# A change to a kernel

A Trainium2 kernel in raw Bass. Each change is traced through the code before it is run; then its result is given, and at the end why.

## The inputs

From the reference program:

~~~python
kernel_name = 'mk_conv_preact_d2_conv_nhwc256_80073b'
_drawn_inputs = setup_inputs
def setup_inputs(seed: int = 0):
    np.random.seed(seed)
    _w = jnp.asarray
    def _rec_inputs():
        import jax
        import jax.numpy as jnp
        _gk = jax.random.key(seed)
        x = -0.000125 + 0.9999 * jax.random.normal(jax.random.fold_in(_gk, 1), (8, 128, 128, 256), jnp.float32)
        return x
    x = _rec_inputs()
    def _L0_conv_setup():
        import jax, jax.numpy as jnp
        import numpy as np
        B, H, W, C = (8, 128, 128, 256)
        key = jax.random.key(seed)
        k1, k2 = jax.random.split(key)
        x = jax.random.normal(k1, (B, H, W, C), dtype=jnp.float32)
        gamma = jax.random.normal(k2, (), dtype=jnp.float32)
        return {'x': x, 'gamma': gamma}
    _L0_conv_all = _L0_conv_setup()
    _L0_conv_in = {k: v for k, v in _L0_conv_all.items() if k in ('gamma', )}
    del _L0_conv_all
    def _L1_conv_setup():
        import jax, jax.numpy as jnp
        import numpy as np
        B, H, W, C = (32, 64, 64, 256)
        CROP = 48
        ITER_N = 5
        def _conv2d_same(y, w, b):
            out = jax.lax.conv_general_dilated(y, w, window_strides=(1, 1), padding='SAME', dimension_numbers=('NHWC', 'HWIO', 'NHWC'))
            return out + b
        key = jax.random.key(seed)
        k0, k1, k2 = jax.random.split(key, 3)
        x = jax.random.normal(k0, (B, H, W, C), dtype=jnp.float32)
        w1 = jax.random.normal(k1, (3, 3, C, C), dtype=jnp.float32) * 0.02
        b1 = jnp.zeros((C,), dtype=jnp.float32)
        w2 = jax.random.normal(k2, (3, 3, C, C), dtype=jnp.float32) * 0.02
        b2 = jnp.zeros((C,), dtype=jnp.float32)
        return {'x': x, 'w1': w1, 'b1': b1, 'w2': w2, 'b2': b2}
    _L1_conv_all = _L1_conv_setup()
    _L1_conv_in = {k: v for k, v in _L1_conv_all.items() if k in ('w1', 'b1', 'w2', 'b2', )}
    del _L1_conv_all
    return {
        "x": x,
        "L0_conv_gamma": _L0_conv_in["gamma"],
        "L1_conv_w1": _L1_conv_in["w1"],
        "L1_conv_b1": _L1_conv_in["b1"],
        "L1_conv_w2": _L1_conv_in["w2"],
        "L1_conv_b2": _L1_conv_in["b2"],
    }
def setup_inputs(seed=0):
    import zlib
    import numpy as np
    out = dict(_drawn_inputs(seed))
    spreads = {'L1_conv_b1': (0.0, 0.8), 'L1_conv_b2': (0.0, 0.3)}
    factors = {'L1_conv_w1': 200.0, 'L1_conv_w2': 8.0}
    for name, (base, spread) in spreads.items():
        noise = np.random.default_rng([zlib.crc32(name.encode()), seed]).standard_normal(out[name].shape)
        drawn = base * np.exp(spread * noise) if base else spread * noise
        out[name] = jnp.asarray(drawn.astype(out[name].dtype))
    for name, factor in factors.items():
        out[name] = (out[name] * factor).astype(out[name].dtype)
    return out
~~~

## The kernel

This version passes the check below. Parts that the changes do not touch are left out, as marked.

~~~python
import concourse.bass as bass
from concourse import mybir
from contextlib import ExitStack
f32 = mybir.dt.float32
f16 = mybir.dt.float16
ALU = mybir.AluOpType
ACT = mybir.ActivationFunctionType
AX = mybir.AxisListType
B, H, W_, C = 8, 128, 128, 256
N = H * W_
P = 128
KB = C // P
GN = C // 32
CROP = 48
CR0 = (H - CROP) // 2
M = CROP * CROP
NJ = M // C
NS_ITER = 5
EPS = 1e-5
CT = 8
CHUNKS = N // (P * CT)
AG = 4
XA = 4
CYC_A = CHUNKS // XA
GPC = XA * CT // AG
AG_PER_CHUNK = CT // AG
HL = 4
H_AHEAD, L_AHEAD = HL - 1, HL - 2
POOL_ALONE, POOL_BESIDE = (0, 1, 3, 4, 6), (0, 1, 2, 3, 4, 5, 6, 7)
DVE_ALONE, DVE_BESIDE = (tuple(q for q in range(GPC) if q not in pool) for pool in (POOL_ALONE, POOL_BESIDE))
XC = 4
CG = CT // 2
FIRST_LOADS = (3, 5, 7, 9)
CROP_LOADS = (11, 13)
GRAN = CHUNKS * CG
GCYC = XC * CG
TB = 2
HT = 4
OB = 2
AHEAD = 2
CW = 2 * CROP
CTILES = M // CW
UPX = 3 * CW
UNITS = M // UPX
UROWS = UPX // NJ
CROPMM = [(jj, m) for jj in range((NJ + 1) // 2) for m in range(KB)]
FIRST = [("gram", 0), ("sums", 2), ("assemble", 1), ("mirror", 1)] + [("crop", 1)] * UNITS + [
    ("means", 1), ("stats", 2), ("rows", 1), ("outer", 1), ("scores", 1), ("maxima", 1), ("exp", 1), ("softmax", 1), ("scale", 1),
    ("matrix", 1), ("split", 1), ("weights", 3), ("squares", 3), ("stats1", 3)] + [("crop_product", 1)] * len(CROPMM) + [
    ("cov", 2)]
FIRST[0] = ("gram", GRAN - sum(c for _, c in FIRST))
SECOND = [("cov_assemble", 1), ("cov_mirror", 1), ("trace", 2), ("normal", 1)] + [("zy", 1), ("tyz", 1)] * (NS_ITER - 2) + [
    ("zv", 2), ("w1", 1), ("alpha", 2), ("gate", 0)]
NAMES = [name for name, _ in FIRST + SECOND]
STEADY = [(c, 0) for _, c in FIRST] + [(0, a) for _, a in SECOND]
A_IN_STEADY = sum(a for _, a in STEADY)
assert A_IN_STEADY % GPC == 0, A_IN_STEADY
A_AT = {"crop": 4, "means": 1, "rows": 1, "maxima": 1, "softmax": 1, "weights": 2, "squares": 1, "stats1": 1,
        "crop_product": 4, "cov": 1, "cov_assemble": 1, "cov_mirror": 1, "trace": 1, "normal": 1,
        "zy": 3, "tyz": 3, "zv": 2, "w1": 1, "alpha": 1, "gate": 1}
def spread(totals):
    plan = []
    for i, name in enumerate(NAMES):
        n, seen, total = NAMES.count(name), NAMES[:i].count(name), totals.get(name, 0)
        plan.append(total * (seen + 1) // n - total * seen // n)
    return plan
OPENING = [(0, a) for a in spread(A_AT)]
assert sum(a for _, a in OPENING) == CYC_A * GPC
LAST = [1] * (len(SECOND) - 1) + [0]
CLOSING = [(c - sum(LAST) * (name == "gram"), 0) for name, c in FIRST] + [(c, 0) for c in LAST]
assert all(min(counts) >= 0 for counts in STEADY + CLOSING)
DVE_LINKS = 45
A_CYCLES_BESIDE = A_IN_STEADY // GPC
def adds_before(b, alone, beside):
    steady = A_CYCLES_BESIDE * beside + (CYC_A - A_CYCLES_BESIDE) * alone + 1
    first_two = CYC_A * (alone + beside) + 2
    if isinstance(b, int) and b < 2:
        return b * (CYC_A * alone + 1)
    return b * steady + (first_two - 2 * steady)
def adds_in_cycle(b, i, alone, beside):
    before = adds_before(b, alone, beside) + i * alone
    return before if isinstance(b, int) and b == 0 else before + A_CYCLES_BESIDE * (beside - alone)
def gsums_before(i, j=0):
    n = sum(1 if jj == 0 else min(2, NJ - 2 * jj) for jj, _ in CROPMM[:i])
    return n + j
def filling(plan, c_step, a_step, a_ahead=0):
    at = [0, 0, 0]
    def a_run(g):
        if g + a_ahead < CYC_A * GPC:
            a_step(g + a_ahead)
    def fill(stage):
        assert NAMES[at[0]] == stage, (NAMES[at[0]], stage)
        for kind, step in ((0, c_step), (1, a_run)):
            for _ in range(plan[at[0]][kind]):
                step(at[1 + kind])
                at[1 + kind] += 1
        at[0] += 1
        if at[2] == 0 and at[0] + 1 < len(plan) and plan[at[0] + 1][1] and not any(a for _, a in plan[:at[0] + 1]):
            for first in range(a_ahead):
                a_step(first)
    return fill
def build(nc, x, gamma, w1, b1, w2, b2, out):
    x_chunks = x.rearrange("b h w c -> (b h w) c").rearrange("(n p t) c -> n p (t c)", p=P, t=CT)
    out_chunks = out.rearrange("b h w c -> (b h w) c").rearrange("(n p t) c -> n p (t c)", p=P, t=CT)
    x_crop = x[:, CR0:CR0 + CROP, CR0:CR0 + CROP, :].rearrange("b (t r) w c -> b r w t c", r=2)
    tap = [w[1, 1, :, :].rearrange("(k p) n -> p k n", p=P) for w in (w1, w2)]
    ctx = ExitStack()
    with ctx:
        def sb(name, shape, dt=f32):
            return ctx.enter_context(nc.sbuf_tensor(name, shape, dt))
        def sem(name):
            return ctx.enter_context(nc.semaphore(name))
        xa = sb("xa", [P, XA, CT * C])
        hl = sb("hl", [P, HL, AG, 2 * C], f16)
        accp = sb("accp", [P, AG * C])
        accd = sb("accd", [P, AG * C])
        xc = sb("xc", [P, XC, CT * C])
        hT = sb("hT", [P, HT, 2, 2, P], f16)
        lT = sb("lT", [P, HT, 2, 2, P], f16)
        ob = sb("ob", [P, OB, CT * C])
        wf = sb("wf", [P, KB, 2, C], f16)
        beta = sb("beta", [P, C])
        gsum = sb("gsum", [P, KB, C])
        xcr = sb("xcr", [CW, CTILES, C])
        xcT = sb("xcT", [P, KB, 2, M], f16)
        ghl = sb("ghl", [P, KB, NJ, 2, C], f16)
        g32 = sb("g32", [P, 2, 2 * C])
        Sx = sb("Sx", [P, KB, C + 2])
        S, rhs2 = Sx[:, :, 0:C], Sx[:, :, C:C + 2]
        Cm = sb("Cm", [P, KB, C])
        V = sb("V", [P, KB, C])
        Wm = sb("Wm", [P, KB, C])
        wsp = sb("wsp", [P, KB, 2, C], f16)
        prod = sb("prod", [P, KB, C])
        e0 = prod[:, :, :].rearrange("p k c -> p (k c)")
        YZ = sb("YZ", [P, KB, 2, C])
        e1 = YZ[:, 0, :, :].rearrange("p a c -> p (a c)")[:, 0:3 * P]
        Tm = V
        dg = g32[:, :, :].rearrange("p a (n c) -> p (a n) c", c=P)[:, 0:3 * KB, :].rearrange("p (n k) c -> p n k c", k=KB)
        ident = sb("ident", [P, P])
        i15 = sb("i15", [P, KB, C])
        onesf = sb("onesf", [P, P])
        zero16 = sb("zero16", [P, 2 * C], f16)
# ... lines 144 to 179 left out
        def bank(name):
            return ctx.enter_context(nc.psum_tensor(name, [P, 512], f32))
        P0, P1, MA, MB = bank("P0"), bank("P1"), bank("MA"), bank("MB")
        TP = [bank(f"TP{i}") for i in range(TB)]
        OP = [bank(f"OP{i}") for i in range(TB)]
        def cov_banks(a_of, c_of):
            return (P0, P1) if c_of is not None else (TP[0], TP[1])
        const_in = sem("const_in")
        const_ok = sem("const_ok")
# ... lines 189 to 205 left out
        e = {n: sem("e_" + n) for n in (
            "gram e0 e1 tdone s01 mirror acc sbc st gst ve r dg rows means expo den wsp_h wsp wdone wT_ps wT proj "
            "st1 gst1 ve1 r1 nb1 cov e0c e1c tdonec s01c mirrorc td sc trps tr sq z0 y0ps y0 "
            "v1 zvps y0c w1ps z2 ez ab dg2 rows2 wfh wf crop_free").split()}
        block = ctx.enter_context(nc.Block())
        @block.sync
        def _(sp):
            def load_a(n4, g, first=False):
                if not first:
                    free = sp.snap(n4 * 2 + 2 * (g + 1))
                    sp.wait_ge(l_done, free)
                    sp.wait_ge(xa_free_pool, free)
                sp.dma_start(xa[:, g % XA, :], x_chunks[n4 + g]).then_inc(xa_in[g % XA], 16)
            def load_cycles(b, lo, hi):
                with sp.Fori(lo, hi) as i:
                    n4 = sp.snap(b * CHUNKS + i * XA)
                    for s in range(XA):
                        load_a(n4, s)
            def load_crop(b, r):
                if not isinstance(b, int) or b > 0:
                    sp.wait_ge(e["crop_free"], b)
                sp.dma_start(xcr[r * CROP:(r + 1) * CROP, :, :], x_crop[b, r]).then_inc(crop_in, 16)
            def load_c(b, c):
                sp.wait_ge(t_done, b * GRAN + (c + 1) * CG)
                sp.dma_start(xc[:, c % XC, :], x_chunks[b * CHUNKS + c]).then_inc(xc_in[c % XC], 16)
            def store(b, c):
                complete = sp.snap(b * (GRAN // 2) + ((c + 1) * CG // 2 + 1))
                sp.wait_ge(even_done, complete)
                sp.wait_ge(odd_done, complete)
                sp.dma_start(out_chunks[b * CHUNKS + c], ob[:, c % OB, :]).then_inc(stored[c % OB], 16)
# ... lines 236 to 244 left out
            load_a(0, 3, first=True)
            load_cycles(0, 1, CYC_A)
            for r in range(2):
                load_crop(0, r)
            load_cycles(1, 0, 1)
            for r in range(2):
                load_crop(1, r)
            load_cycles(1, 1, CYC_A)
            for c in range(XC):
                load_c(0, c)
            with sp.Fori(1, B - 1) as b:
# ... lines 256 to 265 left out
                for s in range(XA):
                    load_a(ba * CHUNKS + 2 * XA, s)
                    load_c(b, s)
                load_cycles(ba, 3, CYC_A)
            for b in (B - 2, B - 1):
                for c in range(CHUNKS):
# ... lines 272 to 279 left out
        def _(pool):
# ... lines 281 to 296 left out
            pool.sem_inc(odd_done, 1)
            def add_group(before, b64, g, sums):
                cyc, q = divmod(g, GPC)
                if q not in sums:
                    return
                k, s = sums.index(q), q // 2
                done = cyc * len(sums) + k + 1
                pool.wait_ge(xa_in[s], b64 + 16 * (cyc + 1))
                pool.wait_ge(accp_done, before + done)
                grp_x = xa[:, s, (q % 2) * AG * C:(q % 2 + 1) * AG * C]
                nc.gpsimd.tensor_tensor(accp[:, :], accp[:, :], grp_x, ALU.add).then_inc(accp_done, 1)
                if k + 1 == len(sums) or sums[k + 1] // 2 != s:
                    pool.wait_ge(accp_done, before + (done + 1))
                    pool.sem_inc(xa_free_pool, AG_PER_CHUNK)
            def cycles(b, lo, hi):
                with pool.Fori(lo, hi) as i:
                    before = pool.snap(adds_in_cycle(b, i, len(POOL_ALONE), len(POOL_BESIDE)))
                    b64 = pool.snap(b * (CYC_A * 16) + i * 16)
                    for q in range(GPC):
                        add_group(before, b64, q, POOL_ALONE)
            def add_beta(h0, g):
                if g % 2 == 0:
                    return
                c, i = divmod(g, CG)
                pool.wait_ge(copied, h0 + (g // 2 + 2))
                dst = ob[:, c % OB, 2 * i * C:(2 * i + 2) * C].rearrange("p (t c) -> p t c", t=2)
                nc.gpsimd.tensor_tensor(dst, dst, beta[:, :].rearrange("p (a c) -> p a c", a=1).broadcast_to([P, 2, C]),
                                        ALU.add).then_inc(odd_done, 1)
            def pass_c(b):
                pool.wait_ge(e["ab"], b + 1)
                with pool.Fori(0, GRAN // GCYC) as i:
                    h0 = pool.snap(b * (GRAN // 2) + i * (GCYC // 2))
                    for g in range(GCYC):
                        add_beta(h0, g)
            def middle(b, n1, plan, c_of=None, a_of=None):
                if c_of is not None:
                    pool.wait_ge(e["ab"], b)
                    h0 = pool.snap(c_of * (GRAN // 2))
                bcm = pool.snap(b * len(CROPMM))
                if a_of is not None:
                    before = pool.snap(adds_before(a_of, len(POOL_ALONE), len(POOL_BESIDE)))
                    b64 = pool.snap(a_of * (CYC_A * 16))
                fill = filling(plan, lambda g: add_beta(h0, g), lambda g: add_group(before, b64, g, POOL_BESIDE))
                for stage in ["gram", "sums", "assemble", "mirror"] + ["crop"] * UNITS:
                    fill(stage)
                pool.wait_ge(e["ve"], n1)
                nc.gpsimd.tensor_tensor(cc[:, 0, :], ve[:, :], nhalf[:, :], ALU.pow).then_inc(e["r"], 1)
                for stage in NAMES[NAMES.index("means"):NAMES.index("squares")]:
                    fill(stage)
                pool.wait_ge(e["ve1"], n1)
                nc.gpsimd.tensor_tensor(r1[:, :], ve[:, :], nhalf[:, :], ALU.pow).then_inc(e["r1"], 1)
                fill("squares")
                fill("stats1")
                for i, (jj, m) in enumerate(CROPMM):
                    pool.wait_ge(g32_done, bcm + (i + 1))
                    gs = gsum[:, m, :]
                    for j in range(min(2, NJ - 2 * jj)):
                        src = g32[:, i % 2, j * C:(j + 1) * C]
                        if jj == 0 and j == 0:
                            nc.gpsimd.tensor_tensor(gs, src, g32[:, i % 2, C:2 * C], ALU.add).then_inc(gs_done, 1)
                        elif jj:
                            pool.wait_ge(gs_done, b * (2 * (NJ - 1)) + gsums_before(i, j))
                            nc.gpsimd.tensor_tensor(gs, gs, src, ALU.add).then_inc(gs_done, 1)
                    fill("crop_product")
                fill("cov")
                fill("cov_assemble")
                fill("cov_mirror")
                pool.wait_ge(e["tr"], n1)
                nc.gpsimd.tensor_tensor(sq[:, :], tr[:, :], half[:, :], ALU.pow).then_inc(e["sq"], 1)
                for stage in NAMES[NAMES.index("trace"):]:
                    fill(stage)
            cycles(0, 0, CYC_A)
            middle(0, 1, OPENING, a_of=1)
            with pool.Fori(1, B - 1) as b:
                ba = pool.snap(b + 1)
                middle(b, ba, STEADY, c_of=pool.snap(b - 1), a_of=ba)
                cycles(ba, A_CYCLES_BESIDE, CYC_A)
            middle(B - 1, B, CLOSING, c_of=B - 2)
            pass_c(B - 1)
        @block.scalar
        def _(act):
            act.sem_inc(gh_done, 2)
            act.sem_inc(copied, 1)
            def split_group(b32, b64, g):
                cyc, q = divmod(g, GPC)
                s = q // 2
                act.wait_ge(xa_in[s], b64 + 16 * (cyc + 1))
                act.wait_ge(hl_free, b32 + (g + 1))
                src = xa[:, s, (q % 2) * AG * C:(q % 2 + 1) * AG * C].rearrange("p (t c) -> p t c", t=AG)
                nc.scalar.activation(hl[:, q % HL, :, 0:C], src, ACT.Copy).then_inc(h_done, 1)
            def cycles(b, lo, hi, ahead):
                def cycle(i, end):
                    b32 = act.snap(b * (CYC_A * GPC) + i * GPC)
                    b64 = act.snap(b * (CYC_A * 16) + i * 16)
                    for q in range(ahead, end):
                        split_group(b32, b64, q)
                with act.Fori(lo, hi - 1) as i:
                    cycle(i, GPC + ahead)
                cycle(hi - 1, GPC)
            def split_t(g0, g):
                act.wait_ge(t_done, g0 + (g + 1 + GCYC))
                act.wait_ge(o_done, g0 + (g + 1))
                nc.scalar.activation(hT[:, g % HT].rearrange("p k t c -> p (k t c)"), TP[g % TB][:, :],
                                     ACT.Copy).then_inc(hT_done, 1)
            def evacuate(g0, s16, g):
                if g % 2 == 0:
                    return
                c, i = divmod(g, CG)
                if i == 1:
                    act.wait_ge(stored[c % OB], s16 + 16 * (c // OB + 1))
                act.wait_ge(o_done, g0 + (g + 1 + HT))
                nc.scalar.activation(ob[:, c % OB, 2 * i * C:(2 * i + 2) * C], OP[g % TB][:, :],
                                     ACT.Copy).then_inc(copied, 1)
            def pass_c(b):
# ... lines 411 to 421 left out
                for g in range(GCYC):
                    if g + AHEAD < GCYC:
                        split_t(g0, g + AHEAD)
                    evacuate(g0, s16, g)
            def middle(b, n1, plan, c_of=None, a_of=None):
                b16 = act.snap(b * 2 * UNITS)
                bcm = act.snap(b * len(CROPMM))
                bns = act.snap(b * (NS_ITER - 2))
                if a_of is not None:
                    b32 = act.snap(a_of * (CYC_A * GPC))
                    b64 = act.snap(a_of * (CYC_A * 16))
                if c_of is not None:
                    g0 = act.snap(c_of * GRAN)
                    s16 = act.snap(c_of * (CHUNKS // OB * 16))
                    for g in range(AHEAD):
                        split_t(g0, g)
                def c_step(g):
                    if g + AHEAD < GRAN:
                        split_t(g0, g + AHEAD)
                    evacuate(g0, s16, g)
                filler = filling(plan, c_step, lambda g: split_group(b32, b64, g), H_AHEAD)
                act.wait_ge(e["gram"], n1)
                if c_of is not None:
                    act.wait_ge(e["ab"], b)
                nc.scalar.activation(e0[:, :], P0[:, :], ACT.Copy).then_inc(e["e0"], 1)
                filler("gram")
                filler("sums")
                filler("assemble")
                act.wait_ge(e["mirror"], n1)
                nc.scalar.activation(S[:, 1, 0:P], MB[:, 384:512], ACT.Copy).then_inc(e["s01"], 1)
                filler("mirror")
                for u in range(UNITS):
                    for k in range(KB):
                        act.wait_ge(crop_t, b16 + (2 * u + k + 1))
                        nc.scalar.activation(
                            xcT[:, k, 0, :].rearrange("p (j c) -> p j c", j=NJ)[:, :, u * UROWS:(u + 1) * UROWS],
                            (MA, MB)[k][:, 0:UPX].rearrange("p (c j) -> p j c", j=NJ), ACT.Copy).then_inc(crop_h, 1)
                    filler("crop")
                for stage in ("means", "stats", "rows", "outer", "scores", "maxima"):
                    filler(stage)
                act.wait_ge(e["expo"], n1)
# ... lines 463 to 465 left out
                last.then_inc(e["den"], 1)
                for stage in ("exp", "softmax", "scale", "matrix"):
                    filler(stage)
                act.wait_ge(e["wdone"], n1)
                nc.scalar.activation(wsp[:, :, 0, :], Wm[:, :, :], ACT.Copy).then_inc(e["wsp_h"], 1)
                filler("split")
                act.wait_ge(e["wT_ps"], n1)
                nc.scalar.activation(prod[:, :, :].rearrange("p k c -> p (k c)"), cov_banks(a_of, c_of)[1][:, :],
                                     ACT.Copy).then_inc(e["wT"], 1)
                filler("weights")
                filler("squares")
                filler("stats1")
                act.wait_ge(e["nb1"], n1)
                for i, (jj, m) in enumerate(CROPMM):
                    n = min(2, NJ - 2 * jj) * C
                    act.wait_ge(cm_done, bcm + (i + 1))
                    act.wait_ge(ghl_done, bcm + (i + 1))
                    if i >= 2:
                        act.wait_ge(gs_done, b * (2 * (NJ - 1)) + gsums_before(i - 1))
                    nc.scalar.activation(g32[:, i % 2, 0:n], (MA, MB)[m][:, 0:n], ACT.Identity,
                                         bias=nb1[:, m:m + 1], scale=r1[:, m:m + 1]).then_inc(g32_done, 1)
                    nc.scalar.activation(ghl[:, m, 2 * jj:2 * jj + n // C, 0, :],
                                         (MA, MB)[m][:, 0:n].rearrange("p (j c) -> p j c", c=C), ACT.Identity,
                                         bias=nb1[:, m:m + 1], scale=r1[:, m:m + 1]).then_inc(gh_done, 1)
                    filler("crop_product")
                act.wait_ge(e["cov"], n1)
                nc.scalar.activation(e0[:, :], cov_banks(a_of, c_of)[0][:, :], ACT.Copy).then_inc(e["e0c"], 1)
                filler("cov")
                filler("cov_assemble")
                act.wait_ge(e["mirrorc"], n1)
                nc.scalar.activation(S[:, 1, 0:P], MB[:, 384:512], ACT.Copy).then_inc(e["s01c"], 1)
                filler("cov_mirror")
                filler("trace")
                act.wait_ge(e["y0ps"], n1)
                nc.scalar.activation(YZ[:, :, 0, :], MA[:, :].rearrange("p (k c) -> p k c", k=KB),
                                     ACT.Copy).then_inc(e["y0"], 1)
                filler("normal")
                for i in range(NS_ITER - 2):
                    filler("zy")
                    act.wait_ge(tyz_done, bns + (i + 1))
                    nc.scalar.activation(YZ[:, 0].rearrange("p a c -> p (a c)"), MA[:, :], ACT.Copy).then_inc(yz_act, 1)
                    filler("tyz")
                filler("zv")
                act.wait_ge(e["z2"], n1)
                nc.scalar.activation(ez[:, :], z2[:, :], ACT.Exp, scale=-1.0).then_inc(e["ez"], 1)
                filler("w1")
                filler("alpha")
                act.wait_ge(e["wfh"], n1)
                act.wait_ge(o_done, b * GRAN + HT)
                nc.scalar.activation(wf[:, :, 0, :], prod[:, :, :], ACT.Copy).then_inc(e["wf"], 1)
                filler("gate")
            cycles(0, 0, CYC_A, 0)
            act.wait_ge(w2_ps, 1)
            nc.scalar.activation(gam[:, :], MA[:, 0:1], ACT.Copy).then_inc(w2_ok, 1)
            nc.scalar.activation(w2r[:, :, :].rearrange("p k c -> p (k c)"), MB[:, :], ACT.Copy).then_inc(w2_ok, 1)
            middle(0, 1, OPENING, a_of=1)
            with act.Fori(1, B - 1) as b:
                ba = act.snap(b + 1)
                middle(b, ba, STEADY, c_of=act.snap(b - 1), a_of=ba)
                cycles(ba, A_CYCLES_BESIDE, CYC_A, H_AHEAD)
            middle(B - 1, B, CLOSING, c_of=B - 2)
            pass_c(B - 1)
        @block.vector
        def _(dve):
# ... lines 530 to 543 left out
            def clear_sums():
                nc.vector.memset(accp[:, :], 0.0).then_inc(accp_done, 1)
                nc.vector.memset(accd[:, :], 0.0).then_inc(accd_done, 1)
            def split_group(b32, b64, before, g, sums):
                cyc, q = divmod(g, GPC)
                s = q // 2
                done = cyc * len(sums) + sum(z < q for z in sums) + 1
                grp_x = xa[:, s, (q % 2) * AG * C:(q % 2 + 1) * AG * C]
                if q in sums:
                    dve.wait_ge(xa_in[s], b64 + 16 * (cyc + 1))
                    dve.wait_ge(accd_done, before + done)
                    nc.vector.tensor_tensor(accd[:, :], accd[:, :], grp_x, ALU.add).then_inc(accd_done, 1)
                dve.wait_ge(h_done, b32 + (g + 1))
                nc.vector.tensor_tensor(hl[:, q % HL, :, C:2 * C], grp_x.rearrange("p (t c) -> p t c", t=AG),
                                        hl[:, q % HL, :, 0:C], ALU.subtract).then_inc(l_done, 1)
            def cycles(b, lo, hi, ahead):
                def cycle(i, end):
                    b32 = dve.snap(b * (CYC_A * GPC) + i * GPC)
                    b64 = dve.snap(b * (CYC_A * 16) + i * 16)
                    before = dve.snap(adds_in_cycle(b, i, len(DVE_ALONE), len(DVE_BESIDE)))
                    for q in range(ahead, end):
                        split_group(b32, b64, before, q, DVE_ALONE)
                with dve.Fori(lo, hi - 1) as i:
                    cycle(i, GPC + ahead)
                cycle(hi - 1, GPC)
            def split_t(g0, g):
                dve.wait_ge(hT_done, g0 + (g + 1))
                sub = nc.vector.tensor_tensor(lT[:, g % HT].rearrange("p k t c -> p (k t c)"), TP[g % TB][:, :],
                                              hT[:, g % HT].rearrange("p k t c -> p (k t c)"), ALU.subtract)
                sub.then_inc(lT_done, 1)
            def evacuate(g0, s16, g):
                if g % 2:
                    return
                c, i = divmod(g, CG)
                if i == 0:
                    dve.wait_ge(stored[c % OB], s16 + 16 * (c // OB + 1))
                dve.wait_ge(o_done, g0 + (g + 1 + HT))
                dst = ob[:, c % OB, 2 * i * C:(2 * i + 2) * C].rearrange("p (t c) -> p t c", t=2)
                nc.vector.tensor_tensor(dst, OP[g % TB][:, :].rearrange("p (t c) -> p t c", t=2),
                                        beta[:, :].rearrange("p (a c) -> p a c", a=1).broadcast_to([P, 2, C]),
                                        ALU.add).then_inc(even_done, 1)
            def pass_c(b):
# ... lines 586 to 597 left out
                for g in range(GCYC):
                    if g + AHEAD < GCYC:
                        split_t(g0, g + AHEAD)
                    evacuate(g0, s16, g)
            def middle(b, n1, plan, c_of=None, a_of=None):
                if a_of is not None:
                    b32 = dve.snap(a_of * (CYC_A * GPC))
                    b64 = dve.snap(a_of * (CYC_A * 16))
                    before = dve.snap(adds_before(a_of, len(DVE_ALONE), len(DVE_BESIDE)))
                    before_alone = dve.snap(adds_in_cycle(a_of, 0, len(DVE_ALONE), len(DVE_BESIDE)))
                if c_of is not None:
                    dve.wait_ge(e["ab"], b)
                    g0 = dve.snap(c_of * GRAN)
# ... lines 611 to 613 left out
                def c_step(g):
                    if g + AHEAD < GRAN:
                        split_t(g0, g + AHEAD)
                    evacuate(g0, s16, g)
                def a_step(g):
                    if g < sum(a for _, a in plan):
                        split_group(b32, b64, before, g, DVE_BESIDE)
                    else:
                        split_group(b32, b64, before_alone, g, DVE_ALONE)
                filler = filling(plan, c_step, a_step, L_AHEAD)
                b16 = dve.snap(b * 2 * UNITS)
                bcm = dve.snap(b * len(CROPMM))
                bns = dve.snap(b * (NS_ITER - 2))
                b0 = dve.snap(b * DVE_LINKS)
                links = [0]
                def link(ins):
                    links[0] += 1
                    ins.then_inc(dve_link, 1)
                    dve.wait_ge(dve_link, b0 + links[0])
                tt, ts, stt = nc.vector.tensor_tensor, nc.vector.tensor_scalar, nc.vector.scalar_tensor_tensor
                cp = nc.vector.tensor_copy
                def diag(dst, ps, junk=0):
                    for k in range(KB):
                        last = nc.vector.tensor_tensor_reduce(out=Tm[:, k, junk:junk + P], in0=ps[k], in1=ident[:, :], scale=1.0,
                                                              scalar=0.0, op0=ALU.mult, op1=ALU.add,
                                                              accum_out=dst[:, k:k + 1])
                    return last
                def row_products(dst, row, matrix, junk):
                    return nc.vector.tensor_tensor_reduce(out=junk, in0=row, in1=matrix, scale=1.0, scalar=0.0,
                                                          op0=ALU.mult, op1=ALU.add, accum_out=dst)
                def stationary(cols):
                    return tt(dg[:, 2], onesf[:, :].rearrange("p (a c) -> p a c", a=1).broadcast_to([P, KB, P]),
                              cols.rearrange("p (n a) -> p n a", a=1).broadcast_to([P, KB, P]), ALU.mult)
                def diagonals(cols, n):
                    return tt(dg[:, 0:n].rearrange("p n k c -> p (n k) c"),
                              ident[:, :].rearrange("p (a c) -> p a c", a=1).broadcast_to([P, n * KB, P]),
                              cols.rearrange("p (n a) -> p n a", a=1).broadcast_to([P, n * KB, P]), ALU.mult)
                def assemble(e0n, tn, dn):
                    dve.wait_ge(e[e0n], n1)
                    tt(S[:, 0, :], e0[:, 0:C], e0[:, C:2 * C], ALU.add)
                    link(tt(S[:, 1, P:C], e1[:, 0:P], e1[:, 2 * P:3 * P], ALU.add))
                    dve.wait_ge(e[tn], n1)
                    tt(S[:, 0, :], S[:, 0, :], MB[:, 0:C], ALU.add)
                    tt(S[:, 1, P:C], S[:, 1, P:C], MB[:, C:3 * P], ALU.add).then_inc(e[dn], 1)
                dve.wait_ge(e["gram"], n1)
                cp(e1[:, :], P1[:, 0:3 * P]).then_inc(e["e1"], 1)
                dve.wait_ge(accp_done, adds_before(n1, len(POOL_ALONE), len(POOL_BESIDE)))
                dve.wait_ge(accd_done, adds_before(n1, len(DVE_ALONE), len(DVE_BESIDE)))
                link(tt(accd[:, :], accd[:, :], accp[:, :], ALU.add))
                filler("gram")
                link(tt(accd[:, 0:2 * C], accd[:, 0:2 * C], accd[:, 2 * C:4 * C], ALU.add))
                tt(accd[:, 0:C], accd[:, 0:C], accd[:, C:2 * C], ALU.add).then_inc(e["acc"], 1)
                filler("sums")
                dve.wait_ge(e["e1"], n1)
                assemble("e0", "tdone", "st")
                filler("assemble")
                dve.wait_ge(e["sbc"], n1)
                dve.wait_ge(e["st"], n1)
# ... lines 672 to 675 left out
                cp(rhs2[:, :, 1], st[:, 0:2])
                if a_of is not None:
                    clear_sums()
                filler("mirror")
                for u in range(UNITS):
                    for k in range(KB):
                        dve.wait_ge(crop_h, b16 + (2 * u + k + 1))
                        cols = slice(u * UROWS, (u + 1) * UROWS)
                        tt(xcT[:, k, 1, :].rearrange("p (j c) -> p j c", j=NJ)[:, :, cols],
                           (MA, MB)[k][:, 0:UPX].rearrange("p (c j) -> p j c", j=NJ),
                           xcT[:, k, 0, :].rearrange("p (j c) -> p j c", j=NJ)[:, :, cols],
                           ALU.subtract).then_inc(crop_l, 1)
                    filler("crop")
                dve.wait_ge(e["means"], n1)
                link(cp(gst[:, :], MA[:, 256:260]))
                link(tt(tmp[:, :], gst[:, 0:2], gst[:, 0:2], ALU.mult))
# ... lines 692 to 696 left out
                link(stt(out=cc[:, 2, :], in0=gst[:, 0:2], scalar=-float(N), in1=st[:, 0:2], op0=ALU.mult, op1=ALU.add))
                filler("means")
                dve.wait_ge(e["r"], n1)
                diagonals(cc[:, :, :].rearrange("p n k -> p (n k)"), 3).then_inc(e["dg"], 1)
                filler("stats")
                dve.wait_ge(e["rows"], n1)
                dve.wait_ge(e["s01"], n1)
                for k in range(KB):
                    last = stt(out=Cm[:, k, :], in0=MB[:, C:2 * C], scalar=ncc[:, 0, k:k + 1], in1=S[:, k, :],
                               op0=ALU.mult, op1=ALU.add)
                link(last)
                filler("rows")
                for k in range(KB):
                    last = stt(out=Cm[:, k, :], in0=MA[:, 0:C], scalar=ncc[:, 1, k:k + 1], in1=Cm[:, k, :],
                               op0=ALU.mult, op1=ALU.add)
                link(last)
                filler("outer")
                for k in range(KB):
                    last = stt(out=Cm[:, k, :], in0=Cm[:, k, :], scalar=cc[:, 0, k:k + 1], in1=MB[:, 0:C],
                               op0=ALU.mult, op1=ALU.mult)
                link(last)
                filler("scores")
                link(nc.vector.reduce_max(tmp[:, :], Cm[:, :, :], AX.X))
                ts(nmx[:, :], tmp[:, :], -1.0, None, ALU.mult).then_inc(e["expo"], 1)
                filler("maxima")
                filler("exp")
                dve.wait_ge(e["den"], n1)
                link(nc.vector.reciprocal(tmp[:, :], den[:, :]))
# ... lines 725 to 727 left out
                link(last)
                filler("softmax")
                for k in range(KB):
                    dv = V[:, k, k * P:(k + 1) * P]
                    last = stt(out=dv, in0=ident[:, :], scalar=cc[:, 0, k:k + 1], in1=dv, op0=ALU.mult, op1=ALU.add)
                link(last)
                filler("scale")
                link(cp(Wm[:, :, :], V[:, :, :]))
                for k in range(KB):
                    dw = Wm[:, k, k * P:(k + 1) * P]
                    last = tt(dw, dw, ident[:, :], ALU.add)
                last.then_inc(e["wdone"], 1)
                filler("matrix")
                filler("split")
                dve.wait_ge(e["wsp_h"], n1)
                tt(wsp[:, :, 1, :], Wm[:, :, :], wsp[:, :, 0, :], ALU.subtract).then_inc(e["wsp"], 1)
# ... lines 744 to 755 left out
                stt(out=st1[:, 2:4], in0=sqs[:, :], scalar=1.0 / N, in1=tmp[:, :], op0=ALU.mult,
                    op1=ALU.add).then_inc(e["st1"], 1)
                filler("weights")
                dve.wait_ge(e["gst1"], n1)
                link(cp(gst1[:, :], MA[:, 256:260]))
# ... lines 761 to 763 left out
                link(tt(acol[:, :], bcol[:, :], gst1[:, 0:2], ALU.subtract))
                filler("squares")
                dve.wait_ge(e["r1"], n1)
                tt(nb1[:, :], acol[:, :], r1[:, :], ALU.mult).then_inc(e["nb1"], 1)
                filler("stats1")
                for i, (jj, m) in enumerate(CROPMM):
                    nj = min(2, NJ - 2 * jj)
                    src = g32[:, i % 2, 0:nj * C].rearrange("p (j c) -> p j c", j=nj)
                    dve.wait_ge(g32_done, bcm + (i + 1))
                    dve.wait_ge(gh_done, bcm + (i + 1 + 2))
                    tt(ghl[:, m, 2 * jj:2 * jj + nj, 1, :], src, ghl[:, m, 2 * jj:2 * jj + nj, 0, :],
                       ALU.subtract).then_inc(ghl_done, 1)
                    filler("crop_product")
                dve.wait_ge(e["cov"], n1)
                cp(e1[:, :], cov_banks(a_of, c_of)[1][:, 0:3 * P]).then_inc(e["e1c"], 1)
                link(diag(sc, [MA[:, k * P:(k + 1) * P] for k in range(KB)]))
                link(ts(nsc[:, :], sc[:, :], -1.0 / M, None, ALU.mult))
                filler("cov")
                dve.wait_ge(e["e1c"], n1)
                assemble("e0c", "tdonec", "sc")
                filler("cov_assemble")
                dve.wait_ge(e["s01c"], n1)
                dve.wait_ge(e["sc"], n1)
# ... lines 787 to 790 left out
                diag(td, [S[:, k, k * P:(k + 1) * P] for k in range(KB)]).then_inc(e["td"], 1)
                filler("cov_mirror")
                dve.wait_ge(e["trps"], n1)
                link(nc.vector.reduce_sum(tr[:, :], MA[:, 256:258], AX.X))
# ... lines 795 to 797 left out
                stt(out=YZ[:, :, 1, :], in0=Cm[:, :, :], scalar=-0.5, in1=i15[:, :, :], op0=ALU.mult,
                    op1=ALU.add).then_inc(e["z0"], 1)
                filler("trace")
                filler("normal")
                for i in range(NS_ITER - 2):
                    dve.wait_ge(zy_done, bns + (i + 1))
                    stt(out=Tm[:, :, :], in0=MB[:, :].rearrange("p (k c) -> p k c", k=KB), scalar=-0.5,
                        in1=i15[:, :, :], op0=ALU.mult, op1=ALU.add).then_inc(t_ready, 1)
                    filler("zy")
                    dve.wait_ge(tyz_done, bns + (i + 1))
                    cp(YZ[:, 1].rearrange("p a c -> p (a c)"), MB[:, :]).then_inc(yz_dve, 1)
                    if i < NS_ITER - 3:
                        filler("tyz")
                dve.wait_ge(yz_act, bns + (NS_ITER - 2))
                dve.wait_ge(yz_dve, bns + (NS_ITER - 2))
                link(nc.vector.reduce_sum(v1[:, :], YZ[:, :, 0, :], AX.X))
                stationary(v1[:, :]).then_inc(e["v1"], 1)
                filler("tyz")
                dve.wait_ge(e["zvps"], n1)
                for k in range(KB):
# ... lines 818 to 822 left out
                stationary(tmp[:, :]).then_inc(e["y0c"], 1)
                filler("zv")
                dve.wait_ge(e["w1ps"], n1)
                link(tt(Tm[:, 0, :], MA[:, 0:C], b1r[:, :], ALU.add))
# ... lines 827 to 830 left out
                tt(z2[:, :], tmp[:, :], b2c[:, :], ALU.add).then_inc(e["z2"], 1)
                filler("w1")
                dve.wait_ge(e["ez"], n1)
                link(ts(tmp[:, :], ez[:, :], 1.0, None, ALU.add))
# ... lines 835 to 840 left out
                diagonals(ab[:, :, :].rearrange("p n k -> p (n k)"), 2).then_inc(e["dg2"], 1)
                filler("alpha")
                dve.wait_ge(e["rows2"], n1)
                tt(prod[:, :, :], Wm[:, :, :], MB[:, 0:C].rearrange("p (a c) -> p a c", a=1).broadcast_to([P, KB, C]),
# ... lines 845 to 849 left out
                tt(wf[:, :, 1, :], prod[:, :, :], wf[:, :, 0, :], ALU.subtract).then_inc(e["ab"], 1)
                filler("gate")
                assert links[0] == DVE_LINKS, links[0]
            clear_sums()
            cycles(0, 0, CYC_A, 0)
            dve.wait_ge(const_in, 4 * 16)
            dve.wait_ge(w2_ok, 2)
            middle(0, 1, OPENING, a_of=1)
            with dve.Fori(1, B - 1) as b:
                ba = dve.snap(b + 1)
                middle(b, ba, STEADY, c_of=dve.snap(b - 1), a_of=ba)
                cycles(ba, A_CYCLES_BESIDE, CYC_A, L_AHEAD)
            middle(B - 1, B, CLOSING, c_of=B - 2)
            pass_c(B - 1)
        @block.tensor
        def _(pe):
# ... lines 866 to 870 left out
            def transposed(ps, src):
                for m in range(KB):
                    for k in range(KB):
                        last = nc.tensor.transpose(ps[:, (KB * m + k) * P:(KB * m + k + 1) * P],
                                                   src[:, k, m * P:(m + 1) * P], ident[:, :])
                return last
            def zero(ps, n, first, last):
                return mm(ps[:, 0:n], zero16[:, 0:P], zero16[:, 0:n], start=first, stop=last)
            def open_gram():
                zero(P0, 2 * C, True, False)
                zero(P1, 3 * P, True, False)
            def close_gram():
                zero(P0, 2 * C, False, True)
                zero(P1, 3 * P, False, True).then_inc(e["gram"], 1)
            def gram_group(b32, g):
                pe.wait_ge(l_done, b32 + (g + 1 + AG_PER_CHUNK * XA))
                for t in range(AG):
                    h = hl[:, g % HL, t, :]
                    mm(P0[:, :], h[:, 0:P], h, start=False, stop=False)
                    last = mm(P1[:, 0:3 * P], h[:, P:C], h[:, P:2 * C], start=False, stop=False)
                last.then_inc(hl_free, 1)
            def cycles(b, lo, hi):
                with pe.Fori(lo, hi) as i:
                    b32 = pe.snap(b * (CYC_A * GPC) + i * GPC)
                    for q in range(GPC):
                        gram_group(b32, q)
            def transposes(g0, c16, g):
                c, i = divmod(g, CG)
                if i == 0:
                    pe.wait_ge(xc_in[c % XC], c16 + 16 * (c // XC + 1))
                pe.wait_ge(lT_done, g0 + (g + 1))
                for k in range(KB):
                    for t in range(2):
                        src = xc[:, c % XC, (2 * i + t) * C + k * P:(2 * i + t) * C + (k + 1) * P]
                        last = nc.tensor.transpose(TP[g % TB][:, (2 * k + t) * P:(2 * k + t + 1) * P], src, ident[:, :])
                last.then_inc(t_done, 1)
            def products(g0, h0, g):
                pe.wait_ge(lT_done, g0 + (g + 1 + TB))
                pe.wait_ge(copied if g % 2 else even_done, h0 + (g // 2 + 1))
                for t in range(2):
                    o = OP[g % TB][:, t * C:(t + 1) * C]
                    terms = [(a, k, w) for k in range(KB) for a, w in ((hT, 0), (hT, 1), (lT, 0))]
                    for n, (a, k, w) in enumerate(terms):
                        last = mm(o, a[:, g % HT, k, t, :], wf[:, k, w, :], start=(n == 0), stop=(n + 1 == len(terms)))
                last.then_inc(o_done, 1)
            def c_ready(n1):
                pe.wait_ge(e["ab"], n1)
# ... lines 918 to 936 left out
            def mat(dst, lhs, rhs, w=C):
                for m in range(KB):
                    for k in range(KB):
                        last = mm(dst(m), lhs(k)[:, m * P:(m + 1) * P], rhs(k), start=(k == 0), stop=(k == KB - 1))
                return last
            def mirror(e0n, e1n, tn, sn, mn, n1, filler, stage, between):
                tr = nc.tensor.transpose
                pe.wait_ge(e[e0n], n1)
                pe.wait_ge(e[e1n], n1)
                tr(MB[:, 0:P], e0[:, C:C + P], ident[:, :])
                tr(MB[:, P:2 * P], e1[:, P:2 * P], ident[:, :])
                tr(MB[:, 2 * P:3 * P], e1[:, 2 * P:3 * P], ident[:, :]).then_inc(e[tn], 1)
                between()
                filler(stage)
                pe.wait_ge(e[sn], n1)
                tr(MB[:, 3 * P:4 * P], S[:, 0, P:C], ident[:, :]).then_inc(e[mn], 1)
            def middle(b, n1, plan, c_of=None, a_of=None):
                if a_of is not None:
                    b32 = pe.snap(a_of * (CYC_A * GPC))
# ... lines 956 to 962 left out
                def c_step(g):
                    if g + AHEAD < GRAN:
                        transposes(g0, c16, g + AHEAD)
                    products(g0, h0, g)
                def a_step(g):
                    if g == 0:
                        pe.wait_ge(e["e0"], n1)
                        pe.wait_ge(e["e1"], n1)
                        open_gram()
                    gram_group(b32, g)
# ... lines 973 to 978 left out
                def channel_sums():
                    pe.wait_ge(e["acc"], n1)
                    mm(MA[:, 0:C], onesf[:, :], accd[:, 0:C], start=True, stop=True).then_inc(e["sbc"], 1)
# ... lines 982 to 986 left out
                for u in range(UNITS):
# ... lines 988 to 993 left out
                    filler("crop")
                pe.wait_ge(crop_l, b16 + (2 * UNITS + 2))
                pe.sem_inc(e["crop_free"], 1)
                pe.wait_ge(e["gst"], n1)
                mm(MA[:, C:C + 4], grp[:, :], st1[:, :], start=True, stop=True).then_inc(e["means"], 1)
                filler("means")
                filler("stats")
                pe.wait_ge(e["dg"], n1)
                mm(MB[:, :], onesf[:, :], dg[:, 0:2].rearrange("p n k c -> p (n k c)"), start=True, stop=True)
                mm(MA[:, 0:C], onesf[:, :], dg[:, 2].rearrange("p k c -> p (k c)"), start=True,
                   stop=True).then_inc(e["rows"], 1)
                for stage in NAMES[NAMES.index("rows"):NAMES.index("weights")]:
                    filler(stage)
# ... lines 1007 to 1016 left out
                for i, (jj, m) in enumerate(CROPMM):
# ... lines 1018 to 1024 left out
                    filler("crop_product")
                pe.wait_ge(ghl_done, bcm + (len(CROPMM) + 2))
                pe.wait_ge(gh_done, bcm + (len(CROPMM) + 2))
                q0, q1 = cov_banks(a_of, c_of)
                pe.wait_ge(e["wT"], n1)
# ... lines 1030 to 1036 left out
                for k in range(KB):
                    last = mm(MA[:, 0:C], onesf[:, :], gsum[:, k, :], start=(k == 0), stop=(k == KB - 1))
                last.then_inc(e["cov"], 1)
                filler("cov")
                mirror("e0c", "e1c", "tdonec", "sc", "mirrorc", n1, filler, "cov_assemble", lambda: None)
# ... lines 1042 to 1090 left out
_INS = ["x", "L0_conv_gamma", "L1_conv_w1", "L1_conv_b1", "L1_conv_w2", "L1_conv_b2"]
def kernel(**inputs):
# ... lines 1093 to 1098 left out
    for name in _INS:
# ... lines 1100 to 1103 left out
        args.append(nc.dram_tensor(f"in_{name}", a.shape, _mybir.dt.from_np(a.dtype), kind="ExternalInput").ap())
    args.append(nc.dram_tensor("out_0", (B, H, W_, C), f32, kind="ExternalOutput").ap())
# ... lines 1106 to 1109 left out
~~~

## The check

Each version is built for the chip and then run in the instruction-level simulator with its race detector on. The run must end, and the outputs must be finite and agree with the reference within bounds. A version can fail by a data race, a semaphore race, a deadlock, NaN or inf, wrong values, a read of memory that it has not written, or a refusal by the build. The simulator fills memory that was never written with NaN and refuses most reads of bytes that still belong to an earlier tile.

## Change 1, to the kernel above

~~~diff
--- before.py
+++ after.py
@@ -44,31 +44,36 @@
 UNITS = M // UPX
 UROWS = UPX // NJ
 CROPMM = [(jj, m) for jj in range((NJ + 1) // 2) for m in range(KB)]
-FIRST = [("gram", 0), ("sums", 2), ("assemble", 1), ("mirror", 1)] + [("crop", 1)] * UNITS + [
-    ("means", 1), ("stats", 2), ("rows", 1), ("outer", 1), ("scores", 1), ("maxima", 1), ("exp", 1), ("softmax", 1), ("scale", 1),
-    ("matrix", 1), ("split", 1), ("weights", 3), ("squares", 3), ("stats1", 3)] + [("crop_product", 1)] * len(CROPMM) + [
-    ("cov", 2)]
-FIRST[0] = ("gram", GRAN - sum(c for _, c in FIRST))
-SECOND = [("cov_assemble", 1), ("cov_mirror", 1), ("trace", 2), ("normal", 1)] + [("zy", 1), ("tyz", 1)] * (NS_ITER - 2) + [
-    ("zv", 2), ("w1", 1), ("alpha", 2), ("gate", 0)]
-NAMES = [name for name, _ in FIRST + SECOND]
-STEADY = [(c, 0) for _, c in FIRST] + [(0, a) for _, a in SECOND]
-A_IN_STEADY = sum(a for _, a in STEADY)
-assert A_IN_STEADY % GPC == 0, A_IN_STEADY
-A_AT = {"crop": 4, "means": 1, "rows": 1, "maxima": 1, "softmax": 1, "weights": 2, "squares": 1, "stats1": 1,
-        "crop_product": 4, "cov": 1, "cov_assemble": 1, "cov_mirror": 1, "trace": 1, "normal": 1,
-        "zy": 3, "tyz": 3, "zv": 2, "w1": 1, "alpha": 1, "gate": 1}
+FIRST = ["gram", "sums", "assemble", "mirror"] + ["crop"] * UNITS + [
+    "means", "stats", "rows", "outer", "scores", "maxima", "exp", "softmax", "scale", "matrix", "split", "weights", "squares",
+    "stats1"] + ["crop_product"] * len(CROPMM) + ["cov"]
+SECOND = ["cov_assemble", "cov_mirror", "trace", "normal"] + ["zy", "tyz"] * (NS_ITER - 2) + ["zv", "w1", "alpha", "gate"]
+NAMES = FIRST + SECOND
+STEADY_C = {"sums": 2, "assemble": 1, "mirror": 1, "crop": UNITS, "means": 1, "stats": 2, "rows": 1, "outer": 1, "scores": 1,
+            "maxima": 1, "exp": 1, "softmax": 1, "scale": 1, "matrix": 1, "split": 1, "weights": 3, "squares": 3,
+            "stats1": 3, "crop_product": len(CROPMM), "cov": 2}
+STEADY_A = {"cov_assemble": 1, "cov_mirror": 1, "trace": 2, "normal": 1, "zy": 3, "tyz": 3, "zv": 2, "w1": 1, "alpha": 2}
+OPENING_A = {"gram": 1, "sums": 1, "crop": 4, "means": 1, "rows": 1, "maxima": 1, "softmax": 1, "weights": 2, "squares": 1,
+             "stats1": 1, "crop_product": 3, "cov_assemble": 1, "cov_mirror": 1, "trace": 1, "normal": 1, "zy": 3, "tyz": 3,
+             "zv": 2, "w1": 1, "alpha": 1, "gate": 1}
+CLOSING_C = {"sums": 2, "assemble": 1, "mirror": 1, "crop": UNITS, "means": 1, "stats": 2, "rows": 1, "outer": 1, "scores": 1,
+             "maxima": 1, "exp": 1, "softmax": 1, "scale": 1, "matrix": 1, "split": 1, "weights": 3, "squares": 3,
+             "stats1": 3, "crop_product": len(CROPMM), "cov": 2, "cov_assemble": 1, "cov_mirror": 1, "trace": 1,
+             "normal": 1, "zy": 3, "tyz": 3, "zv": 1, "w1": 1, "alpha": 1}
 def spread(totals):
     plan = []
     for i, name in enumerate(NAMES):
         n, seen, total = NAMES.count(name), NAMES[:i].count(name), totals.get(name, 0)
         plan.append(total * (seen + 1) // n - total * seen // n)
     return plan
-OPENING = [(0, a) for a in spread(A_AT)]
-assert sum(a for _, a in OPENING) == CYC_A * GPC
-LAST = [1] * (len(SECOND) - 1) + [0]
-CLOSING = [(c - sum(LAST) * (name == "gram"), 0) for name, c in FIRST] + [(c, 0) for c in LAST]
-assert all(min(counts) >= 0 for counts in STEADY + CLOSING)
+def all_of_c(totals):
+    assert "gram" not in totals and sum(totals.values()) <= GRAN
+    return spread({"gram": GRAN - sum(totals.values()), **totals})
+STEADY = list(zip(all_of_c(STEADY_C), spread(STEADY_A)))
+OPENING = [(0, a) for a in spread(OPENING_A)]
+CLOSING = [(c, 0) for c in all_of_c(CLOSING_C)]
+A_IN_STEADY = sum(STEADY_A.values())
+assert A_IN_STEADY % GPC == 0 and sum(OPENING_A.values()) == CYC_A * GPC
 DVE_LINKS = 45
 A_CYCLES_BESIDE = A_IN_STEADY // GPC
 def adds_before(b, alone, beside):
~~~

### Trace

1. The diff has one region, in plan construction only.
 - `FIRST`/`SECOND` become plain name lists, and `NAMES` is their concatenation.
 - `STEADY_C`, `STEADY_A` and `CLOSING_C` hold totals spread per stage.
 - `A_AT` becomes `OPENING_A`: it gains `"gram": 1` and `"sums": 1`, `crop_product` goes 4 to 3, and `cov` goes 1 to 0.
 - `all_of_c` computes the gram count, and the asserts are regrouped.
 - No buffer, bank or semaphore line changes. What moves is where the step functions run, touching `hl`, `xa`, `accp`, P0/P1, `h_done`, `l_done`, `hl_free` and `accp_done`.

2. Constants. N = 16384, so CHUNKS = 16384/1024 = 16. CYC_A = 4, GPC = 4*8/4 = 8, so one batch has 32 A groups. CG = 4 and GRAN = 64. M = 2304, UPX = 288, UNITS = 8. NJ = 9, and CROPMM has 5*2 = 10 entries.

3. Does `STEADY` keep its counts? STEADY_C sums to 2+1+1+8+1+2 = 15, plus nine ones (rows to split) = 24, plus 9 = 33, plus 10 = 43, plus 2 = 45. Gram gets 19, as the old `GRAN - sum(...)` gave. `spread` with total 8 over 8 crops and 10 over 10 products gives one each. STEADY_A is 1+1+2+1+3+3+2+1+2 = 16, with zy and tyz one each; 16 % 8 = 0 and A_CYCLES_BESIDE = 2. Identical to before.

4. Does `CLOSING` keep its counts? 45 plus 1+1+1+1+3+3+1+1+1 = 13 gives 58, so gram is 6. Formerly 19 - 13 = 6, with one for every SECOND stage but gate, including a single step for zv and alpha. Identical. `all_of_c` sees no "gram" key and 58 <= 64, so its assert holds.

5. `OPENING` total: 1+1+4+1+1+1+1+2+1+1+3+1+1+1+1+3+3+2+1+1+1 = 32. The build assert passes. The distribution differs: `plan[0]` is now (0, 1), where it was (0, 0). The first stage with A work was a crop stage before.

6. What does `filling` do with A work in stage 0? The engines' lookahead is primed only by `if at[2] == 0 and at[0] + 1 < len(plan) and plan[at[0] + 1][1] and not any(a for _, a in plan[:at[0] + 1])`, which runs `a_step(first)` for `first in range(a_ahead)`. It is evaluated at the end of a stage, for the stage that follows. For stage 0 nothing precedes it. In `fill("gram")`, `a_run(0)` runs first and makes `at[2]` 1. Then the test fails on `at[2] == 0`, and it fails for every later stage too. So priming never happens in the OPENING middle.
 - In the old plan the first nonzero A stage came after at least `mirror`, so the end of an earlier stage primed 3 groups on the scalar engine and 2 on the vector engine.
 - STEADY still primes: its first A is at `cov_assemble`, and the end of `cov` has `at[2] == 0` with no A in the prefix.

7. What each engine then issues in `middle(0, 1, OPENING, a_of=1)`, with b32 = 32 and b64 = 64:
 - Scalar, a_ahead 3: `a_run(0)` calls `a_step(3)`, so it splits group 3, then 4, 5 and so on to 31. Groups 0, 1 and 2 are never converted to `hl[..., 0:C]`. That is 29 `h_done` increments instead of 32.
 - Vector, a_ahead 2: its first group is 2, and groups 0 and 1 are never subtracted. That is 30 `l_done` increments.
 - Tensor, gram groups: `gram_group(b32, g)` starts at g = 0 after `open_gram`. Part of PE's middle is left out, but its printed `a_step` has the `g == 0` case.

8. Semaphore values at this point. After batch 0, `h_done` is 32: `cycles(0, 0, CYC_A, 0)` runs all 32 groups. `l_done`: the load line waits for `n4 * 2 + 2 * (g + 1)`, which is 10 for chunk 4, whose slot held chunk 0's two groups, so the initial value is 8 and it now stands at 40. `hl_free`: group g waits for g + 1 and reuses the slot of g - 4, so a ring of HL = 4 implies an initial 4 (the initial increment is left out), now 36.

9. Scalar at `filler("gram")`: group 3 waits `xa_in[1] >= 64 + 16*(0+1)` = 80, met by `load_cycles(1, 0, 1)`, and `hl_free >= 36`, met. It writes slot 3 and `h_done` becomes 33. The preceding `e0` copy was already issued, so `e["e0"]` is available.

10. Vector at `filler("gram")`: `cp(e1...)` precedes it, and `accp_done >= adds_before(1, 5, 8)` = 21 is met (one clear plus 20 adds). Group 2 has g < 32, so it takes DVE_BESIDE, which is empty since POOL_BESIDE holds all eight; no accumulation. It then executes `dve.wait_ge(h_done, b32 + (g + 1))` = 35. Present value: 33.

11. Can the scalar engine supply 35? Its next A step is group 4 in `filler("sums")`: `act.wait_ge(hl_free, b32 + (g + 1))` = 37. That needs one more `hl_free`, from PE finishing batch 1's group 0. PE's group 0 waits `l_done >= 32 + 1 + AG_PER_CHUNK * XA` = 33 + 8 = 41. Present value is 40, and the next increment is the vector engine's group 2, stuck at `h_done >= 35`. The cycle is closed: vector waits for scalar (35), scalar waits for PE (37), PE waits for vector (41).

12. Does the hidden initial `hl_free` rescue it? With a larger initial value the scalar engine would still contribute only 29 increments in this middle, reaching 61. The vector engine's last group, 31, waits for 64 inside its own middle. Scalar's following middle first waits `e["gram"]` at 2, which requires PE to finish all of batch 1's groups and so the missing `l_done` counts: 40 + 30 = 70, against 72 for PE's group 31. It hangs either way.

13. Pool at `gram`: `accp_done >= 21 + 1` = 22 waits for the clear in the vector engine's `mirror` stage. Could it add to uncleared sums? No, the counting line closes that. Alone it would merely delay pool, but the vector engine never reaches `clear_sums()`, so pool stays parked too.

14. Could a race surface before the stop? Scalar's new write of slot 3 is guarded by `hl_free >= 36`, and the chunk it reads is guarded by `xa_in[1] >= 80`. PE's `open_gram` over P0/P1 waits for `e["e0"]` and `e["e1"]`, the readers of those banks. Pool and vector issue nothing unordered. No earlier failure is found.

15. Weighing: the steady and closing plans are unchanged. The opening plan puts A work in stage 0, where the priming line cannot fire, leaving the first three scalar and two vector groups undone. The resulting three-engine wait cycle occurs in the first middle on every schedule. The forecast is a hang.

Verdict before the run: it deadlocks (chance of passing: 2 in 100).

### Result

The version deadlocked.

~~~text
DeadlockException: Deadlock detected!
simulate(): machine quiescent with 48 timeline(s) still parked — deadlock:
  core 0 I-136: parked on SemWait { wait: SyncWait { sync_type: semaphore, id: 197, ant_name: Some("e_crop_free"), wait_mode: sem_ge_imm, wait_value: Some(1), wait_reg: None }, receive_overhead_ns: 0 }
  core 0 I-1730: parked on SemWait { wait: SyncWait { sync_type: semaphore, id: 113, ant_name: Some("hl_free"), wait_mode: sem_ge_imm, wait_value: Some(37), wait_reg: None }, receive_overhead_ns: 8 }
  core 0 I-3471: parked on SemWait { wait: SyncWait { sync_type: semaphore, id: 111, ant_name: Some("h_done"), wait_mode: sem_ge_imm, wait_value: Some(35), wait_reg: None }, receive_overhead_ns: 7 }
[cut]
~~~

## Trying a fix

Step 6 of the trace found this fault, and step 11 its wait cycle: in the message I-3471 parks on `h_done` 35 and I-1730 on `hl_free` 37; the tensor engine's wait is cut. A repair must prime the lookahead groups before A work in stage 0.

~~~diff
--- before.py
+++ after.py
@@ -96,4 +96,7 @@
     def fill(stage):
         assert NAMES[at[0]] == stage, (NAMES[at[0]], stage)
+        if at[0] == 0 and plan[0][1]:
+            for first in range(a_ahead):
+                a_step(first)
         for kind, step in ((0, c_step), (1, a_run)):
             for _ in range(plan[at[0]][kind]):
~~~

Scalar now splits groups 0 to 3 in gram and vector 0 to 2, so `h_done` reaches 35 and `l_done` 41, freeing the slot for group 4. Steady and closing plans have no A work in stage 0. One new risk is scalar's group 8 in the last crop stage: its chunk waits for `crop_free`, but all `crop_h` copies precede it, so that wait should end. Left-out tensor lines keep some doubt; a pass is likely. Chance of passing: 90 in 100.

The patched version passed the check.

The pass confirms that the lookahead groups are now issued and that the scalar engine's group 8 ends its wait; the patched version was not run on a chip. The patch cures the fault, adds no wait other than those of the groups that it now issues, and keeps the A work in `gram` and `sums`. "must prime" is too strong: A work first given at stage 2 or later is primed by the old test. A plan first working at stage 1 would still go unprimed.

## Why change 1 failed

The rule comes from the code: the test reads `plan[at[0] + 1]` after `at[0] += 1`, so it primes at the end of the stage two before the first A stage, and cannot fire for a first A stage at index 0 or 1. Before the change the opening plan began A work in the second crop stage, primed at the end of `mirror`. Such waits are unsatisfiable on a chip as well; the Trainium skill's page on debugging hangs names that as a cause of hangs.

The trace in hindsight. The forecast before the run was right, and steps 7, 10 and 11 decided it.

Step 6 is false in "for the stage that follows": after the increment the test reads the stage one further on. Hence "the end of `cov`" is also false for STEADY: priming falls at the end of the last `crop_product`. Read as written, step 6 would let a first A stage at index 1 prime, which it cannot.

Step 12 is false in "first waits `e["gram"]` at 2": that middle first runs `split_t`, whose wait is `t_done` >= 0+1+16 = 17.

Step 8 inferred the initial `hl_free` and `l_done` values, 4 and 8, from waits, since the increments are left out; the patched version's pass does not measure them.

To carry over. When a change moves work to earlier stages of a plan with lookahead, find the stage end at which the priming test fires for the new first working stage, and check that there is such an end before that stage begins on every engine that runs ahead; a matching total of steps does not show that the first groups are issued.
